# A change to a kernel

A Trainium2 kernel in raw Bass. Each change is traced through the code before it is run; then its result is given, and at the end why.

## The inputs

From the reference program:

~~~python
kernel_name = 'mk_rec_standalone_d1_rec_r8_9eeb9f'
~~~

The reference program's inputs, by name, type and shape:

~~~text
r_dx: float32 [512, 13]
r_sx: int32 [512, 26]
L0_rec_emb_table: float32 [26, 12500, 64]
L0_rec_att_w_W: float32 [64, 64]
L0_rec_att_w_b: float32 [64]
L0_rec_att_d_W: float32 [64, 1]
L0_rec_att_d_b: float32 [1]
L0_rec_bn_gamma: float32 [77]
L0_rec_bn_beta: float32 [77]
L0_rec_w1: float32 [77, 256]
L0_rec_b1: float32 [256]
L0_rec_w2: float32 [256, 128]
L0_rec_b2: float32 [128]
L0_rec_w3: float32 [128, 64]
L0_rec_b3: float32 [64]
L0_rec_wf: float32 [64, 1]
L0_rec_bf: float32 [1]
~~~

## The kernel

This version passes the check below. Parts that the changes do not touch are left out, as marked.

~~~python
import concourse.bass as bass
# ... lines 2 to 8 stand in the diff
AX = mybir.AxisListType
B, F, V, D, A, ND = 512, 26, 12500, 64, 64, 13
H1, H2, H3 = 256, 128, 64
FEA = D + ND
EPS = 1e-5
H, C, K, T = 2, 4, 16, 4
BH = B // H
Q = 32
NDELTA = F // 2 - 1
# ... lines 18 to 31 stand in the diff
    with ExitStack() as ctx:
        def sb(name, shape, dt=F32):
            return ctx.enter_context(nc.sbuf_tensor(name, shape, dt))
        def ps(name, shape):
            return ctx.enter_context(nc.psum_tensor(name, shape, F32))
# ... lines 37 to 43 stand in the diff
        w1_sb = sb("w1_sb", [FEA, H1])
        w2_sb = sb("w2_sb", [128, H1 // 128, H2])
# ... lines 46 to 51 left out
        gamma_sb = sb("gamma_sb", [FEA, 1])
        beta_sb = sb("beta_sb", [FEA, 1])
        eps_sb = sb("eps_sb", [FEA, 1])
        dx_rows = sb("dx_rows", [128, T, FEA])
        sx_raw = sb("sx_raw", [128, C, F], I32)
        field_base = sb("field_base", [128, F], I32)
        sx_wrap = sb("sx_wrap", [128, C, F])
        sx_pos = sb("sx_pos", [128, C, F])
# ... lines 60 to 83 stand in the diff
        bn_tmp = sb("bn_tmp", [FEA, 5])
        feat_n = sb("feat_n", [FEA, B])
        h1 = sb("h1", [128, H1 // 128, B])
# ... lines 87 to 99 stand in the diff
        att_loaded = sem("att_loaded")
        dense_loaded = sem("dense_loaded")
# ... lines 102 to 119 stand in the diff
        max_step = sem("max_step")
        exp_done = sem("exp_done")
        inv_done = sem("inv_done")
        skew_done = sem("skew_done")
        fold_done = sem("fold_done")
        diag_ready = sem("diag_ready")
        compact_ready = sem("compact_ready")
        spread_ready = sem("spread_ready")
        g_ready = sem("g_ready")
# ... lines 129 to 134 stand in the diff
        neg_mean = sem("neg_mean")
        std_done = sem("std_done")
# ... lines 137 to 141 left out
        l3_done = [sem(f"l3_done{h}") for h in range(H)]
        h3_ready = [sem(f"h3_ready{h}") for h in range(H)]
# ... lines 144 to 191 stand in the diff
            sp.dma_start(w3_sb[:, :], w3).then_inc(dense_loaded, 16)
            sp.dma_start(wf_sb[:, :], wf).then_inc(dense_loaded, 16)
            for m in range(H1 // 128):
                sp.dma_start(b1_sb[:, m:m + 1],
                             b1[m * 128:(m + 1) * 128].rearrange("(p n) -> p n", n=1)).then_inc(dense_loaded, 16)
            sp.dma_start(b2_sb[:, :], b2.rearrange("(p n) -> p n", n=1)).then_inc(dense_loaded, 16)
            sp.dma_start(b3_sb[:, :], b3.rearrange("(p n) -> p n", n=1)).then_inc(dense_loaded, 16)
# ... lines 199 to 219 stand in the diff
        @block.gpsimd
        def _(pool):
            nc.gpsimd.iota(field_base[:, :], pattern=[[V, F]], base=0, channel_multiplier=0).then_inc(consts_made, 1)
            nc.gpsimd.memset(ident[:, :], 0.0).then_inc(consts_made, 1)
            nc.gpsimd.memset(eps_sb[:, :], EPS).then_inc(consts_made, 1)
# ... lines 225 to 374 stand in the diff
                    nc.tensor.matmul(z_ps[:, 2 * h + m, 0:BH], w1_sb[:, m * 128:(m + 1) * 128],
                                     feat_n[:, h * BH:(h + 1) * BH], start=True, stop=True).then_inc(l1_done[h], 1)
            for h in range(H):
                for m in range(H1 // 128):
                    pe.wait_ge(h1_ready[h][m], 1)
                    mm = nc.tensor.matmul(l2_ps[h][:, 0:BH], w2_sb[:, m, :], h1[:, m, h * BH:(h + 1) * BH],
                                          start=(m == 0), stop=(m == H1 // 128 - 1))
                mm.then_inc(l2_done[h], 1)
            for h in range(H):
                pe.wait_ge(h2_ready[h], 1)
                nc.tensor.matmul(l3_ps[h][0:H3, 0:BH], w3_sb[:, :], h2[:, h * BH:(h + 1) * BH],
                                 start=True, stop=True).then_inc(l3_done[h], 1)
            for h in range(H):
                pe.wait_ge(h3_ready[h], 1)
                nc.tensor.matmul(z_ps[0:1, h, 0:BH], wf_sb[:, :], h3[:, h * BH:(h + 1) * BH],
# ... lines 390 to 447 stand in the diff
            def relu_bias(dst, src, bias, ready):
                nc.scalar.activation(dst, src, ACT.Relu, bias=bias, scale=1.0).then_inc(ready, 1)
            for h in range(H):
                act.wait_ge(l1_done[h], 1)
                relu_bias(h1[:, 0, h * BH:(h + 1) * BH], z_ps[:, 2 * h, 0:BH], b1_sb[:, 0:1], h1_ready[h][0])
            act.wait_ge(l2_done[1], 1)
            relu_bias(h2[:, BH:B], l2_ps[1][:, 0:BH], b2_sb[:, :], h2_ready[1])
            act.wait_ge(l3_done[1], 1)
            relu_bias(h3[:, BH:B], l3_ps[1][0:H3, 0:BH], b3_sb[:, :], h3_ready[1])
            for h in range(H):
                act.wait_ge(logit_done[h], 1)
                nc.scalar.activation(prob[:, :].rearrange("a (n h c) -> a h n c", h=H, c=C)[:, h],
                                     z_ps[0:1, h, 0:BH].rearrange("a (n c) -> a n c", c=C), ACT.Sigmoid,
# ... lines 461 to 469 stand in the diff
            nc.vector.tensor_scalar(sx_wrap[:, :, :], sx_raw[:, :, :], 0.0, float(V), ALU.is_lt, ALU.mult).then_inc(rows_step, 1)
            dve.wait_ge(rows_step, 1)
# ... lines 472 to 476 left out
            nc.vector.tensor_tensor(rows_f[:, :, 0:F], sx_clip[:, :, :], base.broadcast_to([128, C, F]),
                                    ALU.add).then_inc(rows_step, 1)
# ... lines 479 to 537 stand in the diff
                half = bass.AP(base.tensor, base.offset + F // 2, [part, [FW + 1, F // 2]])
# ... lines 539 to 620 stand in the diff
            dve.wait_ge(std_done, 1)
            dve.wait_ge(dense_loaded, N_DENSE)
            nc.vector.reciprocal(bn_tmp[:, 1:2], bn_tmp[:, 0:1]).then_inc(bn_step, 1)
            dve.wait_ge(bn_step, 2)
            nc.vector.tensor_tensor(bn_tmp[:, 2:3], bn_tmp[:, 1:2], gamma_sb[:, :], ALU.mult).then_inc(bn_step, 1)
            nc.vector.tensor_scalar(bn_tmp[:, 3:4], bn_mv[:, 0:1], -1.0, None, ALU.mult).then_inc(neg_mean, 1)
            dve.wait_ge(neg_mean, 1)
            dve.wait_ge(bn_step, 3)
            nc.vector.scalar_tensor_tensor(out=bn_tmp[:, 4:5], in0=bn_tmp[:, 2:3], scalar=bn_tmp[:, 3:4],
                                           in1=beta_sb[:, :], op0=ALU.mult, op1=ALU.add).then_inc(bn_step, 1)
            dve.wait_ge(bn_step, 4)
            for h in range(H):
                nc.vector.tensor_scalar(feat_n[:, h * BH:(h + 1) * BH], feat[:, h * BH:(h + 1) * BH], bn_tmp[:, 2:3],
                                        bn_tmp[:, 4:5], ALU.mult, ALU.add).then_inc(feat_n_ready[h], 1)
            def relu_bias(dst, src, bias, ready):
                nc.vector.tensor_scalar(dst, src, bias, 0.0, ALU.add, ALU.max).then_inc(ready, 1)
            for h in range(H):
                dve.wait_ge(l1_done[h], 2)
                relu_bias(h1[:, 1, h * BH:(h + 1) * BH], z_ps[:, 2 * h + 1, 0:BH], b1_sb[:, 1:2], h1_ready[h][1])
            dve.wait_ge(l2_done[0], 1)
            relu_bias(h2[:, 0:BH], l2_ps[0][:, 0:BH], b2_sb[:, :], h2_ready[0])
# ... lines 642 to 646 left out
def kernel(**inputs):
# ... lines 648 to 652 left out
    for name in _INS:
        a = np.ascontiguousarray(inputs[name])
        arrays[f"in_{name}"] = a
        args.append(nc.dram_tensor(f"in_{name}", a.shape, mybir.dt.from_np(a.dtype), kind="ExternalInput").ap())
    args.append(nc.dram_tensor("out_prob", (B,), F32, kind="ExternalOutput").ap())
# ... lines 658 to 660 left out
~~~

## The check

Each version is built for the chip and then run in the instruction-level simulator with its race detector on. The run must end, and the outputs must be finite and agree with the reference within bounds. A version can fail by a data race, a semaphore race, a deadlock, NaN or inf, wrong values, a read of memory that it has not written, or a refusal by the build. The simulator fills memory that was never written with NaN and refuses most reads of bytes that still belong to an earlier tile.

## Change 1, to the kernel above

~~~diff
--- before.py
+++ after.py
@@ -2,7 +2,6 @@
 from concourse import mybir
 from contextlib import ExitStack
 F32 = mybir.dt.float32
-F32R = mybir.dt.float32r
 I32 = mybir.dt.int32
 ALU = mybir.AluOpType
 ACT = mybir.ActivationFunctionType
@@ -18,14 +17,18 @@
 NFULL = NDELTA * F
 NPAIR = F * (F - 1) // 2
 FW = F + NDELTA
-U = K // 2
-OPENING = 2
-PROD_RING, RING = 8, 4
-NB = 4
-KB = K // NB
-SPLIT = (1, 5, 7, 9, 11, 13, 15)
-SPLIT_FROM = 9
-NP2 = NPAIR + NPAIR % 2
+NU = T * K // 2
+X = 2 * C
+CS = NPAIR + 1
+UC = C * CS
+ROUNDS = ((0, 436), (436, 436), (872, 432))
+NR = len(ROUNDS)
+PROD_RING, HID_RING = 3, 2
+BLOCKS = ((0, 8), (8, 16), (16, 24), (24, 28), (28, 32))
+LAST = len(BLOCKS) - 1
+NQ = NU // 2
+BATCH = 2 * 2 * C
+FIRST_ROWS = 32
 assert T * K * H * C == B and C * Q == 128 and H * D == 128 and NFULL + F // 2 == NPAIR
 def afm_kernel(nc, dx, sx, table, att_w, att_wb, att_d, att_db, gamma, beta,
                w1, b1, w2, b2, w3, b3, wf, bf, out):
@@ -37,7 +40,7 @@
         def sem(name):
             return ctx.enter_context(nc.semaphore(name))
         ident = sb("ident", [128, 128])
-        att_w_diag = sb("att_w_diag", [128, 128])
+        att_w2 = sb("att_w2", [128, A])
         att_bias = sb("att_bias", [128, 1])
         att_d_slide = sb("att_d_slide", [128, 2 * (K - 1) + Q])
         score_bias = sb("score_bias", [128, 1])
@@ -60,24 +63,18 @@
         sx_clip = sb("sx_clip", [128, C, F])
         rows_f = sb("rows_f", [128, C, Q])
         rows_all = sb("rows_all", [128, 128], I32)
-        rows_now = sb("rows_now", [128, K * H], I32)
-        emb = sb("emb", [128, K, H, D])
-        emb_keep = sb("emb_keep", [128, K, H, D])
-        emb_t = sb("emb_t", [128, T * K, C, FW])
-        prod = sb("prod", [128, PROD_RING, C, NPAIR])
-        hid = sb("hid", [128, RING, C, NPAIR])
-        att_w_high = sb("att_w_high", [128, 128], F32R)
-        att_w_low = sb("att_w_low", [128, 128], F32R)
-        prod_high = sb("prod_high", [128, RING, C, NP2], F32R)
-        prod_low = sb("prod_low", [128, RING, C, NP2], F32R)
+        emb = sb("emb", [128, T * K, H, D])
+        emb_t = sb("emb_t", [128, NU, X, FW])
+        prod = sb("prod", [128, PROD_RING, X, CS])
+        hid = sb("hid", [128, HID_RING, H, UC])
         neg_max = sb("neg_max", [128, 2])
         expd = sb("expd", [128, NPAIR])
         denom = sb("denom", [128, 2])
         att_skew = sb("att_skew", [128, F, FW])
         att_compact = sb("att_compact", [128, F, Q])
         att_diag = sb("att_diag", [128, Q, C, F])
-        pooled_i = sb("pooled_i", [128, 2, KB * C, F])
-        pooled = sb("pooled", [128, T * K * C])
+        pooled_i = sb("pooled_i", [128, 2, BATCH, F])
+        pooled = sb("pooled", [128, BH])
         feat = sb("feat", [FEA, B])
         bn_raw = sb("bn_raw", [FEA, T * H, 6])
         bn_mv = sb("bn_mv", [FEA, 2])
@@ -87,13 +84,11 @@
         h2 = sb("h2", [H2, B])
         h3 = sb("h3", [H3, B])
         prob = sb("prob", [1, B])
-        credit = sb("credit", [1, 4])
-        z_ps = ps("z_ps", [128, C, 512])
+        z_ps = ps("z_ps", [128, 4, 512])
         s_ps = ps("s_ps", [128, 512])
-        tr_ps = ps("tr_ps", [128, 512])
         g_ps = ps("g_ps", [128, 512])
-        x_ps = ps("x_ps", [128, 512])
-        l2_ps, l3_ps = (g_ps, tr_ps), (x_ps, s_ps)
+        tr_ps = [ps(f"tr_ps{i}", [128, 512]) for i in range(2)]
+        l2_ps, l3_ps = (g_ps, tr_ps[0]), (tr_ps[1], s_ps)
         sx_loaded = sem("sx_loaded")
         consts_made = sem("consts_made")
         zeros_made = sem("zeros_made")
@@ -102,18 +97,10 @@
         rows_step = sem("rows_step")
         rows_turned = sem("rows_turned")
         rows_ready = sem("rows_ready")
-        rows_here = sem("rows_here")
-        gathered = [sem(f"gathered{u}") for u in range(U)]
-        kept = [sem(f"kept{u}") for u in range(U)]
-        first_gathered = [sem(f"first_gathered{u}") for u in range(OPENING)]
-        first_turned = sem("first_turned")
-        first_emb_t_ready = sem("first_emb_t_ready")
+        gathered = [sem(f"gathered{u}") for u in range(NU)]
         turned = sem("turned")
         emb_t_ready = sem("emb_t_ready")
         prod_ready = sem("prod_ready")
-        w_split = sem("w_split")
-        high_ready = sem("high_ready")
-        low_ready = sem("low_ready")
         z_ready = sem("z_ready")
         hid_ready = sem("hid_ready")
         scored = sem("scored")
@@ -129,6 +116,7 @@
         g_used = sem("g_used")
         pooled_done = sem("pooled_done")
         dx_turned = sem("dx_turned")
+        dx_ready = sem("dx_ready")
         feat_ready = sem("feat_ready")
         stats_done = sem("stats_done")
         bn_step = sem("bn_step")
@@ -144,48 +132,43 @@
         logit_done = [sem(f"logit_done{h}") for h in range(H)]
         prob_ready = sem("prob_ready")
         stored = sem("stored")
-        POOL_ROUNDS, LAST_POOL_ROUNDS, OWN_POOL_ROUNDS = [4, 6, 8, 10], [4, 5, 6, 7], [15]
-        PART_ROUNDS = K // 2
-        PART_BATCHES = NB // 2
-        HIGH_HALF = (0, 1)
-        MAX_AT, POOL_LATER, LOW_LATER = 3, 4, 2
-        DIAG_ROUNDS, OWN_DIAG_ROUNDS = [2, 3], [12, 13]
-        OWN_EXP, OWN_MAX = 2, 4
-        WARM_GATHER, WARM_PRODUCT, WARM_SOFTMAX, WARM_NORM = 10, 5, 16, 18
+        WARM_GATHER, WARM_SOFTMAX, WARM_NORM = 12, 16, 18
         N_ATT, N_DENSE = 16 * 7, 16 * 13
-        TURNS = {2 * u - 5: u for u in range(3, U + 3)}
-        FIRST_TURNS = {2: 2, 4: 3, 5: 4, 6: 5, 8: 6, 9: 7, 11: 8, 13: 9, 15: 10}
-        def to_turn(k, first, last):
-            unit = (FIRST_TURNS if first else TURNS).get(k)
-            return None if unit is None or (last and unit >= U) else divmod(unit, U)
-        def is_split(t, k):
-            return k in SPLIT and not (isinstance(t, int) and t == 0 and k < SPLIT_FROM)
-        def split_count(t, k):
-            unsplit = sum(1 for early in SPLIT if early < SPLIT_FROM)
-            return t * len(SPLIT) + (SPLIT.index(k) + 1 - unsplit)
-        def landed(t, u):
-            return (t + 1) * 64 - 32 if u < OPENING else (t + 1) * 64
-        def blocks(engine, body):
-            body(0, True, False)
-            with engine.Fori(1, T - 1) as t:
-                body(t, False, False)
-            body(T - 1, False, True)
-        def spread_diagonal(engine, c, copy):
-            engine.wait_ge(compact_ready, T + 1)
-            quad, rows = slice(Q * c, Q * (c + 1)), slice(PART_ROUNDS * H, Q)
-            copy(att_diag[quad, rows, c, :].rearrange("p m i -> p i m"),
-                 att_compact[quad, :, rows]).then_inc(spread_ready, 1)
+        TURN_AT = {1: (0, 1), 2: (1, 1), 30: (29, 1), 31: (30, 1)}
+        for v in range(3, 30):
+            TURN_AT[v] = (v - 1, 0)
+        def turns_at(u, place):
+            return [v for v in range(1, NU) if TURN_AT[v] == (u, place)]
+        def block_of(u):
+            return next(b for b, (lo, hi) in enumerate(BLOCKS) if lo <= u < hi)
+        def block_ended(u):
+            return next((b for b, (_, hi) in enumerate(BLOCKS) if hi == u), None)
+        POOL_AT = {}
+        for b in range(LAST):
+            lo, hi = BLOCKS[b]
+            for i, q in enumerate(range(lo // 2, hi // 2)):
+                POOL_AT.setdefault(min(hi + 4 + i, NU - 1), []).append(q)
+        EARLY_Q = BLOCKS[LAST][0] // 2
+        G_BANK = {EARLY_Q - 1: tr_ps[1][:, :], EARLY_Q: z_ps[:, 0, :], EARLY_Q + 1: z_ps[:, 1, :]}
+        def g_bank(q):
+            return G_BANK.get(q, g_ps[:, :])
+        def diag_piece(copy, b, c, ready):
+            units = BLOCKS[b][1] - BLOCKS[b][0]
+            quad, m = slice(Q * c, Q * (c + 1)), 4 * units
+            copy(att_diag[quad, 0:m, c, :], att_compact[quad, :, 0:m].rearrange("p i m -> p m i")).then_inc(ready, 1)
         block = ctx.enter_context(nc.Block())
         @block.sync
         def _(sp):
             sp.dma_start(sx_raw[:, :, :], sx.rearrange("(g c) f -> g c f", c=C)).then_inc(sx_loaded, 16)
-            sp.wait_ge(zeros_made, 2)
             for h in range(H):
                 p = h * D
-                sp.dma_start(att_w_diag[p:p + D, h * A:(h + 1) * A], att_w).then_inc(att_loaded, 16)
+                sp.dma_start(att_w2[p:p + D, :], att_w).then_inc(att_loaded, 16)
+                sp.dma_start(att_bias[p:p + D, :], att_wb.rearrange("(a n) -> a n", n=1)).then_inc(att_loaded, 16)
+            sp.wait_ge(zeros_made, 1)
+            for h in range(H):
+                p = h * D
                 sp.dma_start(att_d_slide[p:p + D, 2 * (K - 1) + h:2 * (K - 1) + h + 1],
                              att_d).then_inc(att_loaded, 16)
-                sp.dma_start(att_bias[p:p + D, :], att_wb.rearrange("(a n) -> a n", n=1)).then_inc(att_loaded, 16)
             sp.dma_start(score_bias[:, :], att_db.partition_broadcast(128)).then_inc(att_loaded, 16)
             sp.dma_start(w1_sb[:, :], w1).then_inc(dense_loaded, 16)
             sp.dma_start(w2_sb[:, :, :], w2.rearrange("(m p) n -> p m n", p=128)).then_inc(dense_loaded, 16)
@@ -199,21 +182,10 @@
             sp.dma_start(bf_sb[:, :], bf.rearrange("(p n) -> p n", n=1)).then_inc(dense_loaded, 16)
             sp.dma_start(gamma_sb[:, :], gamma.rearrange("(p n) -> p n", n=1)).then_inc(dense_loaded, 16)
             sp.dma_start(beta_sb[:, :], beta.rearrange("(p n) -> p n", n=1)).then_inc(dense_loaded, 16)
-            sp.wait_ge(zeros_made, 3)
+            sp.wait_ge(zeros_made, 2)
             for hh in range(2):
                 sp.dma_start(dx_rows[:, 2 * hh:2 * hh + 2, D:FEA],
                              dx.rearrange("(t p) n -> p t n", p=128)[:, 2 * hh:2 * hh + 2, :]).then_inc(dense_loaded, 16)
-            def body(t, first, last):
-                for u in range(U):
-                    if first:
-                        sp.wait_ge(turned, u + 1)
-                    else:
-                        sp.wait_ge(g_ready, (t - 1) * NB + (u // (U // NB) + 1))
-                    if last:
-                        sp.wait_ge(turned, t * U + (u + 1))
-                    sp.dma_start(emb_keep[:, 2 * u:2 * u + 2, :, :],
-                                 emb[:, 2 * u:2 * u + 2, :, :]).then_inc(kept[u], 16)
-            blocks(sp, body)
             sp.wait_ge(prob_ready, H)
             sp.dma_start(out.rearrange("(a n) -> a n", a=1), prob[:, :]).then_inc(stored, 16)
             sp.wait_ge(stored, 16)
@@ -225,150 +197,116 @@
             pool.wait_ge(consts_made, 3)
             nc.gpsimd.affine_select(out=ident[:, :], in_=ident[:, :], compare_op=ALU.not_equal, fill=1.0,
                                     base=0, pattern=[[-1, 128]], channel_multiplier=1).then_inc(consts_made, 1)
-            def body(t, first, last):
-                if first:
-                    pool.wait_ge(rows_ready, 1)
-                else:
-                    for u in range(U):
-                        pool.wait_ge(gathered[u], landed(t - 1, u))
-                    pool.wait_ge(rows_ready, 2)
-                    pool.wait_ge(kept[0], t * 16)
-                    nc.gpsimd.tensor_copy(rows_now[:, :], rows_all[:, bass.ds(t * (K * H), K * H)]).then_inc(rows_here, 16)
-                    pool.wait_ge(rows_ready, 2)
-                    pool.wait_ge(rows_here, t * 16)
-                for k in range(K):
-                    u = k // 2
-                    if not first and k % 2 == 0 and k > 0:
+            for n in range(T * K):
+                for h in range(H):
+                    g = n * H + h
+                    if g == 0:
+                        pool.wait_ge(rows_ready, 1)
+                    elif g == FIRST_ROWS:
                         pool.wait_ge(rows_ready, 2)
-                        pool.wait_ge(kept[u], t * 16)
-                    for h in range(H):
-                        nc.gpsimd.indirect_dma_start(
-                            emb[:, k, h, :], None, table.rearrange("f v d -> (f v) d"),
-                            bass.IndirectOffsetOnAxis(ap=rows_now[:, k * H + h:k * H + h + 1], axis=0),
-                        ).then_inc(first_gathered[u] if first and k % 2 == 0 and u < OPENING else gathered[u], 16)
-            blocks(pool, body)
+                    nc.gpsimd.indirect_dma_start(
+                        emb[:, n, h, :], None, table.rearrange("f v d -> (f v) d"),
+                        bass.IndirectOffsetOnAxis(ap=rows_all[:, g:g + 1], axis=0),
+                    ).then_inc(gathered[n // 2], 16)
         @block.tensor
         def _(pe):
-            def turn(t, u):
-                pe.wait_ge(gathered[u], landed(t, u))
-                pe.wait_ge(emb_t_ready, (t * U + u) * 2)
-                for j in range(2):
-                    last = nc.tensor.transpose(tr_ps[:, j * 128:(j + 1) * 128],
-                                               emb[:, 2 * u + j, :, :].rearrange("p h d -> p (h d)"), ident[:, :])
+            def turn(v):
+                pe.wait_ge(gathered[v], 2 * H * 16)
+                if v >= 2:
+                    pe.wait_ge(prod_ready, (v - 1) * 2)
+                for kk in range(2):
+                    last = nc.tensor.transpose(tr_ps[v % 2][:, kk * 128:(kk + 1) * 128],
+                                               emb[:, 2 * v + kk, :, :].rearrange("p h d -> p (h d)"), ident[:, :])
                 last.then_inc(turned, 1)
-            def turn_first(u):
-                pe.wait_ge(first_gathered[u], 32)
-                if u > 0:
-                    pe.wait_ge(first_emb_t_ready, u * 2)
-                nc.tensor.transpose(x_ps[:, 0:128], emb[:, 2 * u, :, :].rearrange("p h d -> p (h d)"),
-                                    ident[:, :]).then_inc(first_turned, 1)
-            def turn_second(u):
-                pe.wait_ge(gathered[u], landed(0, u))
-                if u > 0:
-                    pe.wait_ge(emb_t_ready, u * 2)
-                nc.tensor.transpose(tr_ps[:, 128:256], emb[:, 2 * u + 1, :, :].rearrange("p h d -> p (h d)"),
-                                    ident[:, :]).then_inc(turned, 1)
-            def hidden(t, k):
-                n = t * K + k
-                if is_split(t, k):
-                    pe.wait_ge(low_ready, split_count(t, k))
+            def hidden(u, r):
+                n, (lo, width) = u * NR + r, ROUNDS[r]
+                if r == 0:
+                    pe.wait_ge(prod_ready, (u + 1) * 2)
+                if n >= 2:
+                    pe.wait_ge(hid_ready, n - 1)
+                cols = prod[:, u % PROD_RING, :, :].rearrange("p (k c) n -> p k (c n)", k=2)
+                for h in range(H):
+                    rows = slice(h * D, (h + 1) * D)
+                    for kk in range(2):
+                        mm = nc.tensor.matmul(z_ps[kk * A:(kk + 1) * A, 2 * (n % 2) + h, 0:width], att_w2[rows, :],
+                                              cols[rows, kk, lo:lo + width], start=True, stop=True)
+                mm.then_inc(z_ready, 1)
+            def scores(u, h):
+                b = block_of(u)
+                lo, hi = BLOCKS[b]
+                if h == 0:
+                    pe.wait_ge(hid_ready, (u + 1) * NR)
+                    if u == lo and b > 0:
+                        pe.wait_ge(exp_done, b)
+                w = 2 * (u - lo) + h
+                for c in range(C):
+                    mm = nc.tensor.matmul(s_ps[Q * c:Q * (c + 1), 0:NPAIR],
+                                          att_d_slide[:, 2 * (K - 1 - w):2 * (K - 1 - w) + Q],
+                                          hid[:, u % HID_RING, h, c * CS:c * CS + NPAIR],
+                                          start=(u == lo and h == 0), stop=(u == hi - 1 and h == 1))
+                if h == 1:
+                    mm.then_inc(scored, 1)
+            def pool_batch(q):
+                b = block_of(2 * q)
+                lo = BLOCKS[b][0]
+                if b == LAST:
+                    pe.wait_ge(spread_ready, C)
                 else:
-                    pe.wait_ge(prod_ready, (n + 1) * 2)
-                for c in range(C):
-                    if c % 2 == 0 and not (isinstance(t, int) and t * K + k == 0):
-                        pe.wait_ge(hid_ready, n * 2 + (c // 2 - 1))
-                    if is_split(t, k):
-                        high, low = prod_high[:, k % RING, c, :], prod_low[:, k % RING, c, :]
-                        nc.tensor.matmul(z_ps[:, c, 0:NP2], att_w_low[:, :], high, start=True, stop=False)
-                        nc.tensor.matmul(z_ps[:, c, 0:NP2], att_w_high[:, :], low, start=False, stop=False)
-                        mm = nc.tensor.matmul(z_ps[:, c, 0:NP2], att_w_high[:, :], high, start=False, stop=True)
-                    else:
-                        mm = nc.tensor.matmul(z_ps[:, c, 0:NPAIR], att_w_diag[:, :], prod[:, k % PROD_RING, c, 0:NPAIR],
-                                              start=True, stop=True)
-                    if c % 2 == 1:
-                        mm.then_inc(z_ready, 1)
-            def scores(t, k):
-                n = t * K + k
-                pe.wait_ge(hid_ready, (n + 1) * 2)
-                if k == 0 and not (isinstance(t, int) and t == 0):
-                    pe.wait_ge(exp_done, t)
-                parts = isinstance(t, int) and t == T - 1
-                if parts and k == PART_ROUNDS:
-                    pe.wait_ge(feat_ready, 2)
-                for c in range(C):
-                    mm = nc.tensor.matmul((x_ps if parts and k >= PART_ROUNDS else s_ps)[Q * c:Q * (c + 1), 0:NPAIR],
-                                          att_d_slide[:, 2 * (K - 1 - k):2 * (K - 1 - k) + Q],
-                                          hid[:, k % RING, c, :],
-                                          start=(k == 0 or (parts and k == PART_ROUNDS)),
-                                          stop=(k == K - 1 or (parts and k == PART_ROUNDS - 1)))
-                mm.then_inc(scored, 1)
-            def pool_batch(t, q, bank):
-                if bank is not g_ps:
-                    pe.wait_ge(spread_ready, C)
+                    pe.wait_ge(diag_ready, (b + 1) * C)
+                if 0 < q < EARLY_Q - 1:
+                    pe.wait_ge(g_used, q)
                 elif q == 0:
-                    pe.wait_ge(diag_ready, (t + 1) * C + 2)
-                for u in range(q * (U // NB), (q + 1) * (U // NB)):
-                    pe.wait_ge(kept[u], (t + 1) * 16)
-                if bank is g_ps:
-                    pe.wait_ge(g_used, t * NB + (q + 2))
-                for j in range(KB):
-                    k = q * KB + j
+                    pe.wait_ge(dx_ready, 1)
+                elif q == EARLY_Q - 1:
+                    pe.wait_ge(prod_ready, NU * 2)
+                for j in range(4):
+                    n = 4 * q + j
                     for h in range(H):
-                        mm = nc.tensor.matmul(bank[D * h:D * (h + 1), j * C * F:(j + 1) * C * F],
-                                              emb_keep[:, k, h, :],
-                                              att_diag[:, k * H + h, :, :].rearrange("p c i -> p (c i)"),
+                        m = 4 * (n // 2 - lo) + 2 * h + n % 2
+                        mm = nc.tensor.matmul(g_bank(q)[D * h:D * (h + 1), j * C * F:(j + 1) * C * F],
+                                              emb[:, n, h, :],
+                                              att_diag[:, m, :, :].rearrange("p c i -> p (c i)"),
                                               start=True, stop=True)
                 mm.then_inc(g_ready, 1)
-            def turn_dx():
-                pe.wait_ge(dense_loaded, N_DENSE)
-                pe.wait_ge(first_emb_t_ready, OPENING * 2)
-                for t in range(T):
-                    mm = nc.tensor.transpose(x_ps[0:FEA, t * 128:(t + 1) * 128], dx_rows[:, t, :], ident[:, :])
-                mm.then_inc(dx_turned, 1)
             def keep_warm(n, bank):
                 for _ in range(n):
                     nc.tensor.matmul(bank[:, 0:128], ident[:, :], ident[:, :], start=True, stop=True)
             pe.wait_ge(consts_made, 4)
             pe.wait_ge(rows_step, 5)
-            nc.tensor.transpose(x_ps[:, 0:128], rows_f[:, :, :].rearrange("p c j -> p (c j)"),
+            nc.tensor.transpose(tr_ps[1][:, 0:128], rows_f[:, :, :].rearrange("p c j -> p (c j)"),
                                 ident[:, :]).then_inc(rows_turned, 1)
-            keep_warm(WARM_GATHER, g_ps)
+            keep_warm(WARM_GATHER, z_ps[:, 0, :])
+            pe.wait_ge(dense_loaded, N_DENSE)
+            for t in range(T):
+                mm = nc.tensor.transpose(g_ps[0:FEA, t * 128:(t + 1) * 128], dx_rows[:, t, :], ident[:, :])
+            mm.then_inc(dx_turned, 1)
+            keep_warm(WARM_GATHER, z_ps[:, 0, :])
             pe.wait_ge(rows_ready, 2)
-            turn_first(0)
-            keep_warm(WARM_PRODUCT, g_ps)
-            turn_second(0)
+            turn(0)
             pe.wait_ge(att_loaded, N_ATT)
-            def body(t, first, last):
-                for k in range(K):
-                    hidden(t, k)
-                    if first and k in (0, 1):
-                        turn_first(1) if k == 0 else turn_second(1)
-                    if k % 2 == 0 and k > 0:
-                        scores(t, k - 2)
-                        scores(t, k - 1)
-                    elif k == 0 and not first:
-                        scores(t - 1, K - 2)
-                        scores(t - 1, K - 1)
-                    unit = to_turn(k, first, last)
-                    if unit:
-                        turn(t + unit[0], unit[1])
-                    pool_rounds = LAST_POOL_ROUNDS if last else POOL_ROUNDS
-                    if not first and k in pool_rounds:
-                        pool_batch(t - 1, pool_rounds.index(k), g_ps)
-                    if last and k in OWN_POOL_ROUNDS:
-                        pool_batch(t, OWN_POOL_ROUNDS.index(k), g_ps)
-                    if first and k == K // 2 - 2:
-                        turn_dx()
-            blocks(pe, body)
-            scores(T - 1, K - 2)
-            scores(T - 1, K - 1)
-            pe.wait_ge(emb_t_ready, T * U * 2)
-            for q in range(len(OWN_POOL_ROUNDS), PART_BATCHES):
-                pool_batch(T - 1, q, g_ps)
-            keep_warm(WARM_SOFTMAX, tr_ps)
-            for q in range(PART_BATCHES, NB):
-                pool_batch(T - 1, q, z_ps[:, q, :])
-            keep_warm(WARM_NORM, tr_ps)
+            for u in range(NU):
+                late = u > 0 and block_ended(u) is None and u - 1 in [lo for lo, _ in BLOCKS]
+                for v in turns_at(u, 0):
+                    turn(v)
+                hidden(u, 0)
+                for v in turns_at(u, 1):
+                    turn(v)
+                if u > 0 and not late:
+                    scores(u - 1, 0)
+                hidden(u, 1)
+                if u > 0:
+                    scores(u - 1, 0 if late else 1)
+                hidden(u, 2)
+                if late:
+                    scores(u - 1, 1)
+                for q in POOL_AT.get(u, ()):
+                    pool_batch(q)
+            scores(NU - 1, 0)
+            scores(NU - 1, 1)
+            keep_warm(WARM_SOFTMAX, tr_ps[0])
+            for q in range(EARLY_Q, NQ):
+                pool_batch(q)
+            keep_warm(WARM_NORM, tr_ps[0])
             for h in range(H):
                 pe.wait_ge(feat_n_ready[h], 1)
                 for m in range(H1 // 128):
@@ -390,58 +328,58 @@
                                  start=True, stop=True).then_inc(logit_done[h], 1)
         @block.scalar
         def _(act):
-            def exponentials(s, bank):
-                act.wait_ge(max_step, (s + 1) * 2)
-                act.wait_ge(skew_done, s * 2 + 2)
-                nc.scalar.activation(expd[:, :], bank[:, 0:NPAIR], ACT.Exp, bias=neg_max[:, 1:2], scale=1.0,
-                                     accum_out=denom[:, 0:1]).then_inc(exp_done, 1)
-            def spread(t, u):
-                act.wait_ge(turned, t * U + (u + 1))
-                src = tr_ps[:, 0:2 * 128].rearrange("p (x j) -> p x j", j=Q)
-                dst = emb_t[:, bass.ds(t * K + 2 * u, 2), :, :].rearrange("p n c j -> p (n c) j")
+            def spread(v):
+                act.wait_ge(turned, v + 1)
+                src = tr_ps[v % 2][:, 0:X * Q].rearrange("p (x j) -> p x j", j=Q)
+                dst = emb_t[:, v, :, :]
                 nc.scalar.copy(dst[:, :, 0:Q], src).then_inc(emb_t_ready, 1)
                 nc.scalar.copy(dst[:, :, Q:FW], src[:, :, Q - F:FW - F]).then_inc(emb_t_ready, 1)
-            def diagonal(s, c):
+            def relu(u, r):
+                n, (lo, width) = u * NR + r, ROUNDS[r]
+                if r == 0 and u >= HID_RING:
+                    act.wait_ge(scored, u - (HID_RING - 1))
+                act.wait_ge(z_ready, n + 1)
+                nc.scalar.activation(hid[:, u % HID_RING, :, lo:lo + width],
+                                     z_ps[:, 2 * (n % 2):2 * (n % 2) + 2, 0:width], ACT.Relu,
+                                     bias=att_bias[:, :], scale=1.0).then_inc(hid_ready, 1)
+            def exponentials(b):
+                act.wait_ge(max_step, (b + 1) * 2)
+                if b > 0:
+                    act.wait_ge(skew_done, b * 2)
+                nc.scalar.activation(expd[:, :], s_ps[:, 0:NPAIR], ACT.Exp, bias=neg_max[:, 1:2], scale=1.0,
+                                     accum_out=denom[:, 0:1]).then_inc(exp_done, 1)
+            def diagonal(b, c):
                 if c == 0:
-                    act.wait_ge(compact_ready, s + 1)
-                    act.wait_ge(g_used, s * NB + 2)
-                quad = slice(Q * c, Q * (c + 1))
-                nc.scalar.copy(att_diag[quad, :, c, :].rearrange("p m i -> p i m"),
-                               att_compact[quad, :, :]).then_inc(diag_ready, 1)
-            def high_part(t, k):
-                act.wait_ge(prod_ready, (t * K + (k + 1)) * 2)
-                nc.scalar.copy(prod_high[:, k % RING, :, 0:NPAIR], prod[:, k % PROD_RING, :, 0:NPAIR]).then_inc(high_ready, 1)
+                    act.wait_ge(compact_ready, b + 1)
+                    act.wait_ge(zeros_made, 5)
+                    if b > 0:
+                        act.wait_ge(g_ready, BLOCKS[b][0] // 2)
+                diag_piece(nc.scalar.copy, b, c, diag_ready)
             nc.scalar.preload_act_table(ACT.Exp)
-            def body(t, first, last):
-                if first:
-                    act.wait_ge(att_loaded, N_ATT)
-                for k in range(K):
-                    n = t * K + k
-                    if not (first and k < RING):
-                        act.wait_ge(scored, n - (RING - 1))
-                    for half in range(2):
-                        act.wait_ge(z_ready, n * 2 + (half + 1))
-                        nc.scalar.activation(hid[:, k % RING, 2 * half:2 * half + 2, :],
-                                             z_ps[:, 2 * half:2 * half + 2, 0:NPAIR], ACT.Relu,
-                                             bias=att_bias[:, :], scale=1.0).then_inc(hid_ready, 1)
-                        if not first and k == 1 and half == 0:
-                            exponentials(t - 1, s_ps)
-                        if last and k == PART_ROUNDS + OWN_EXP and half == 0:
-                            exponentials(t, s_ps)
-                        ahead = divmod(k + 2, K)
-                        if half == (0 if last and k + 3 == K else HIGH_HALF[k % 2]) and not (last and ahead[0]) and is_split(t + ahead[0], ahead[1]):
-                            high_part(t + ahead[0], ahead[1])
-                    for i in range(2):
-                        if not first and k in DIAG_ROUNDS:
-                            diagonal(t - 1, DIAG_ROUNDS.index(k) * 2 + i)
-                        if last and k in OWN_DIAG_ROUNDS:
-                            diagonal(t, OWN_DIAG_ROUNDS.index(k) * 2 + i)
-                    unit = to_turn(k, first, last)
-                    if unit:
-                        spread(t + unit[0], unit[1])
-            blocks(act, body)
-            exponentials(T, x_ps)
-            spread_diagonal(act, C - 1, nc.scalar.copy)
+            spread(0)
+            act.wait_ge(att_loaded, N_ATT)
+            for u in range(NU):
+                ended = {i: block_ended(u - i) for i in (1, 2, 3)}
+                for v in turns_at(u, 0):
+                    spread(v)
+                relu(u, 0)
+                for v in turns_at(u, 1):
+                    spread(v)
+                if ended[1] is not None:
+                    exponentials(ended[1])
+                relu(u, 1)
+                for i in (2, 3):
+                    if ended[i] is not None:
+                        diagonal(ended[i], 2 * (i - 2))
+                relu(u, 2)
+                for i in (2, 3):
+                    if ended[i] is not None:
+                        diagonal(ended[i], 2 * (i - 2) + 1)
+            exponentials(LAST)
+            act.wait_ge(compact_ready, LAST + 1)
+            act.wait_ge(g_ready, EARLY_Q)
+            for c in range(C // 2):
+                diag_piece(nc.scalar.copy, LAST, c, spread_ready)
             act.wait_ge(bn_step, 1)
             nc.scalar.activation(bn_tmp[:, 0:1], bn_mv[:, 1:2], ACT.Sqrt, bias=eps_sb[:, :], scale=1.0).then_inc(std_done, 1)
             nc.scalar.preload_act_table(ACT.Sigmoid)
@@ -461,9 +399,7 @@
                                      bias=bf_sb[:, :], scale=1.0).then_inc(prob_ready, 1)
         @block.vector
         def _(dve):
-            for i, credited in enumerate((g_used, skew_done, pooled_done, diag_ready)):
-                nc.vector.memset(credit[:, i:i + 1], 0.0).then_inc(credited, 2)
-            for tile in (att_w_diag[:, :], att_d_slide[:, :], dx_rows[:, :, 0:D], att_skew[:, :, :]):
+            for tile in (att_d_slide[:, :], dx_rows[:, :, 0:D], att_skew[:, :, :]):
                 nc.vector.memset(tile, 0.0).then_inc(zeros_made, 1)
             dve.wait_ge(sx_loaded, 16)
             dve.wait_ge(consts_made, 1)
@@ -479,59 +415,36 @@
             nc.vector.tensor_tensor(rows_f[:, :, F:Q], sx_clip[:, :, 0:Q - F],
                                     base[:, :, 0:Q - F].broadcast_to([128, C, Q - F]), ALU.add).then_inc(rows_step, 1)
             dve.wait_ge(rows_turned, 1)
-            nc.vector.tensor_copy(rows_now[:, :], x_ps[:, 0:K * H]).then_inc(rows_ready, 1)
-            nc.vector.tensor_copy(rows_all[:, :], x_ps[:, 0:128]).then_inc(rows_ready, 1)
+            nc.vector.tensor_copy(rows_all[:, 0:FIRST_ROWS], tr_ps[1][:, 0:FIRST_ROWS]).then_inc(rows_ready, 1)
+            nc.vector.tensor_copy(rows_all[:, FIRST_ROWS:128], tr_ps[1][:, FIRST_ROWS:128]).then_inc(rows_ready, 1)
+            nc.vector.memset(prod[:, :, :, NPAIR:CS], 0.0).then_inc(zeros_made, 1)
             nc.vector.memset(att_diag[:, :, :, :], 0.0).then_inc(zeros_made, 1)
-            def spread_first(u):
-                dve.wait_ge(first_turned, u + 1)
-                src = x_ps[:, 0:128].rearrange("p (c j) -> p c j", j=Q)
-                nc.vector.tensor_copy(emb_t[:, 2 * u, :, 0:Q], src).then_inc(first_emb_t_ready, 1)
-                nc.vector.tensor_copy(emb_t[:, 2 * u, :, Q:FW], src[:, :, Q - F:FW - F]).then_inc(first_emb_t_ready, 1)
-            def spread_second(u):
-                dve.wait_ge(turned, u + 1)
-                src = tr_ps[:, 128:256].rearrange("p (c j) -> p c j", j=Q)
-                nc.vector.tensor_copy(emb_t[:, 2 * u + 1, :, 0:Q], src).then_inc(emb_t_ready, 1)
-                nc.vector.tensor_copy(emb_t[:, 2 * u + 1, :, Q:FW], src[:, :, Q - F:FW - F]).then_inc(emb_t_ready, 1)
-            def products(t, k):
-                n = t * K + k
-                opening = isinstance(t, int) and t == 0 and k < 2 * OPENING
-                if opening and k % 2 == 0:
-                    dve.wait_ge(first_emb_t_ready, k + 2)
-                elif opening or k % 2 == 0:
-                    dve.wait_ge(emb_t_ready, (t * U + (k // 2 + 1)) * 2)
-                if not (isinstance(t, int) and t * K + k < PROD_RING):
-                    dve.wait_ge(z_ready, (n - (PROD_RING - 1)) * 2)
-                e = emb_t[:, bass.ds(n, 1), :, :].rearrange("p n c j -> p (n c) j")
-                row = list(e.ap)
-                part, step_c = row[0], row[1]
-                left = bass.AP(e.tensor, e.offset, [part, step_c, [0, NDELTA], [1, F]])
-                right = bass.AP(e.tensor, e.offset + 1, [part, step_c, [1, NDELTA], [1, F]])
-                slot = prod[:, k % PROD_RING, :, :]
-                nc.vector.tensor_tensor(slot[:, :, 0:NFULL].rearrange("p c (s i) -> p c s i", i=F), left, right,
+            def products(v):
+                dve.wait_ge(emb_t_ready, (v + 1) * 2)
+                if v >= PROD_RING:
+                    dve.wait_ge(z_ready, (v - PROD_RING + 1) * NR)
+                t = tr_ps[v % 2][:, :]
+                left = bass.AP(t.tensor, t.offset, [list(t.ap)[0], [Q, X], [0, NDELTA], [1, F]])
+                e = emb_t[:, v, :, :]
+                right = bass.AP(e.tensor, e.offset + 1, [list(e.ap)[0], [FW, X], [1, NDELTA], [1, F]])
+                slot = prod[:, v % PROD_RING, :, :]
+                nc.vector.tensor_tensor(slot[:, :, 0:NFULL].rearrange("p x (s i) -> p x s i", i=F), left, right,
                                         ALU.mult).then_inc(prod_ready, 1)
-                nc.vector.tensor_tensor(slot[:, :, NFULL:NPAIR], e[:, :, 0:F // 2], e[:, :, F // 2:F],
-                                        ALU.mult).then_inc(prod_ready, 1)
-            def split_weights():
-                dve.wait_ge(att_loaded, N_ATT)
-                nc.vector.tensor_copy(att_w_high[:, :], att_w_diag[:, :]).then_inc(w_split, 1)
-                for part in (prod_high, prod_low):
-                    nc.vector.memset(part[:, :, :, NPAIR:NP2].bitcast(F32), 0.0).then_inc(w_split, 1)
-                dve.wait_ge(w_split, 1)
-                nc.vector.tensor_tensor(att_w_low[:, :], att_w_diag[:, :], att_w_high[:, :], ALU.subtract).then_inc(w_split, 1)
-            def low_part(t, k):
-                dve.wait_ge(high_ready, split_count(t, k))
-                nc.vector.tensor_tensor(prod_low[:, k % RING, :, 0:NPAIR], prod[:, k % PROD_RING, :, :],
-                                        prod_high[:, k % RING, :, 0:NPAIR], ALU.subtract).then_inc(low_ready, 1)
-            def maxima(s, rounds, bank):
-                dve.wait_ge(scored, rounds)
-                nc.vector.tensor_reduce(neg_max[:, 0:1], bank[:, 0:NPAIR], AX.X, ALU.max, negate=True).then_inc(max_step, 1)
-                dve.wait_ge(max_step, s * 2 + 1)
+                nc.vector.tensor_tensor(slot[:, :, NFULL:NPAIR],
+                                        t[:, 0:X * Q].rearrange("p (x j) -> p x j", j=Q)[:, :, 0:F // 2],
+                                        e[:, :, F // 2:F], ALU.mult).then_inc(prod_ready, 1)
+            def maxima(b):
+                dve.wait_ge(scored, BLOCKS[b][1])
+                nc.vector.tensor_reduce(neg_max[:, 0:1], s_ps[:, 0:NPAIR], AX.X, ALU.max, negate=True).then_inc(max_step, 1)
+                dve.wait_ge(max_step, b * 2 + 1)
                 nc.vector.scalar_tensor_tensor(out=neg_max[:, 1:2], in0=neg_max[:, 0:1], scalar=score_bias[:, :],
                                                in1=score_bias[:, :], op0=ALU.subtract, op1=ALU.add).then_inc(max_step, 1)
-            def weights(s):
-                dve.wait_ge(exp_done, s + 1)
+            def weights(b):
+                dve.wait_ge(exp_done, b + 1)
                 nc.vector.reciprocal(denom[:, 1:2], denom[:, 0:1]).then_inc(inv_done, 1)
-                dve.wait_ge(inv_done, s + 1)
+                dve.wait_ge(inv_done, b + 1)
+                if b > 0:
+                    dve.wait_ge(compact_ready, b)
                 base = att_skew[:, :, :]
                 part = list(base.ap)[0]
                 full = bass.AP(base.tensor, base.offset + 1, [part, [1, NDELTA], [FW + 1, F]])
@@ -539,82 +452,66 @@
                 nc.vector.tensor_scalar(full, expd[:, 0:NFULL].rearrange("p (s i) -> p s i", i=F),
                                         denom[:, 1:2], None, ALU.mult).then_inc(skew_done, 1)
                 nc.vector.tensor_scalar(half, expd[:, NFULL:NPAIR], denom[:, 1:2], None, ALU.mult).then_inc(skew_done, 1)
-                dve.wait_ge(skew_done, (s + 1) * 2 + 2)
+                dve.wait_ge(skew_done, (b + 1) * 2)
                 lo = Q - NDELTA
                 nc.vector.tensor_copy(att_skew[:, lo:F, Q - F:FW - F], att_skew[:, lo:F, Q:FW]).then_inc(fold_done, 1)
-            def compact(s):
-                dve.wait_ge(fold_done, s + 1)
-                dve.wait_ge(diag_ready, s * C + 2)
+            def compact(b):
+                dve.wait_ge(fold_done, b + 1)
+                if b > 0:
+                    dve.wait_ge(diag_ready, b * C)
                 nc.vector.transpose(att_compact[:, :, :], att_skew[:, :, 0:Q]).then_inc(compact_ready, 1)
-            def pooling(t, q, bank):
-                dve.wait_ge(g_ready, t * NB + (q + 1))
-                dve.wait_ge(pooled_done, t * NB + (q + 1))
-                e = emb_t[:, bass.ds(t * K + q * KB, KB), :, 0:F].rearrange("p n c j -> p (n c) j")
-                nc.vector.tensor_tensor(pooled_i[:, q % 2, :, :], bank[:, 0:KB * C * F].rearrange("p (x i) -> p x i", i=F), e,
+            def pooling(q):
+                dve.wait_ge(g_ready, q + 1)
+                if q >= 2:
+                    dve.wait_ge(pooled_done, q - 1)
+                e = emb_t[:, 2 * q:2 * q + 2, :, 0:F].rearrange("p u x j -> p (u x) j")
+                nc.vector.tensor_tensor(pooled_i[:, q % 2, :, :],
+                                        g_bank(q)[:, 0:BATCH * F].rearrange("p (x i) -> p x i", i=F), e,
                                         ALU.mult).then_inc(g_used, 1)
-                dve.wait_ge(g_used, t * NB + (q + 3))
-                nc.vector.tensor_reduce(pooled[:, bass.ds(t * (K * C) + q * (KB * C), KB * C)], pooled_i[:, q % 2, :, :],
+                dve.wait_ge(g_used, q + 1)
+                nc.vector.tensor_reduce(pooled[:, q * BATCH:(q + 1) * BATCH], pooled_i[:, q % 2, :, :],
                                         AX.X, ALU.add).then_inc(pooled_done, 1)
+            feat_h = feat[:, :].rearrange("p (h n) -> p h n", h=H)
+            GROUP = BH // T
             def statistics(t):
-                dve.wait_ge(pooled_done, (t + 1) * NB + 2)
-                cols = bass.ds(t * (K * C), K * C)
+                dve.wait_ge(pooled_done, (t + 1) * NQ // T)
+                cols = slice(t * GROUP, (t + 1) * GROUP)
                 for h in range(H):
                     nc.vector.tensor_copy(feat_h[0:D, h, cols], pooled[h * D:(h + 1) * D, cols]).then_inc(feat_ready, 1)
-                dve.wait_ge(feat_ready, (t + 1) * H + 2)
+                dve.wait_ge(dx_ready, 1)
+                dve.wait_ge(feat_ready, (t + 1) * H)
                 for h in range(H):
-                    last = nc.vector.bn_stats(bn_raw[:, bass.ds(t * H + h, 1), :].rearrange("p a s -> p (a s)"), feat_h[:, h, cols])
-                    last.then_inc(stats_done, 1)
-            feat_h = feat[:, :].rearrange("p (h n) -> p h n", h=H)
-            def body(t, first, last):
-                pool_rounds = LAST_POOL_ROUNDS if last else POOL_ROUNDS
-                for k in range(K):
-                    if first and k < 2 * OPENING:
-                        spread_first(k // 2) if k % 2 == 0 else spread_second(k // 2)
-                    before = divmod(k - LOW_LATER, K)
-                    parted = not (first and k < LOW_LATER) and is_split(t + before[0], before[1])
-                    hurry = last and k + 1 == K
-                    if parted and hurry:
-                        low_part(t + before[0], before[1])
-                    products(t, k)
-                    if parted and not hurry:
-                        low_part(t + before[0], before[1])
-                    if first:
-                        if k == 2:
-                            split_weights()
-                        elif k == K - 4:
-                            dve.wait_ge(dx_turned, 1)
-                            nc.vector.tensor_copy(feat[D:FEA, :].rearrange("p (h n c) -> p h n c", h=H, c=C),
-                                                  x_ps[D:FEA, :].rearrange("p (n h c) -> p h n c", h=H, c=C)).then_inc(feat_ready, 2)
-                        continue
-                    if k == MAX_AT:
-                        maxima(t - 1, t * K, s_ps)
-                    if k == MAX_AT + 1:
-                        weights(t - 1)
-                        compact(t - 1)
-                    if k - POOL_LATER in pool_rounds:
-                        pooling(t - 1, pool_rounds.index(k - POOL_LATER), g_ps)
-                    if k - POOL_LATER - 1 == pool_rounds[-1] and not last:
-                        statistics(t - 1)
-                    if last and k == PART_ROUNDS + OWN_MAX:
-                        maxima(t, t * K + PART_ROUNDS, s_ps)
-                    if last and k == PART_ROUNDS + OWN_MAX + 1:
-                        weights(t)
-                        compact(t)
-            blocks(dve, body)
-            for k in range(K - LOW_LATER, K):
-                if is_split(T - 1, k):
-                    low_part(T - 1, k)
-            statistics(T - 2)
-            for q in range(len(OWN_POOL_ROUNDS)):
-                pooling(T - 1, q, g_ps)
-            maxima(T, T * K, x_ps)
-            dve.wait_ge(diag_ready, T * C + 2)
-            weights(T)
-            compact(T)
-            for c in range(C - 1):
-                spread_diagonal(dve, c, nc.vector.tensor_copy)
-            for q in range(len(OWN_POOL_ROUNDS), NB):
-                pooling(T - 1, q, g_ps if q < PART_BATCHES else z_ps[:, q, :])
+                    nc.vector.bn_stats(bn_raw[:, t * H + h, :], feat_h[:, h, cols]).then_inc(stats_done, 1)
+            dve.wait_ge(dx_turned, 1)
+            nc.vector.tensor_copy(feat[D:FEA, :].rearrange("p (h n c) -> p h n c", h=H, c=C),
+                                  g_ps[D:FEA, :].rearrange("p (n h c) -> p h n c", h=H, c=C)).then_inc(dx_ready, 1)
+            dve.wait_ge(zeros_made, 4)
+            products(0)
+            for u in range(NU):
+                if u + 1 < NU:
+                    products(u + 1)
+                if block_ended(u) is not None:
+                    maxima(block_ended(u))
+                if block_ended(u - 1) is not None:
+                    weights(block_ended(u - 1))
+                    compact(block_ended(u - 1))
+                for q in POOL_AT.get(u - 1, ()):
+                    pooling(q)
+                    if q % (NQ // T) == NQ // T - 1:
+                        statistics(q // (NQ // T))
+            for q in POOL_AT[NU - 1]:
+                pooling(q)
+                if q % (NQ // T) == NQ // T - 1:
+                    statistics(q // (NQ // T))
+            maxima(LAST)
+            weights(LAST)
+            compact(LAST)
+            dve.wait_ge(compact_ready, LAST + 1)
+            dve.wait_ge(g_ready, EARLY_Q)
+            for c in range(C // 2, C):
+                diag_piece(nc.vector.tensor_copy, LAST, c, spread_ready)
+            for q in range(EARLY_Q, NQ):
+                pooling(q)
             statistics(T - 1)
             dve.wait_ge(stats_done, T * H)
             nc.vector.bn_aggr(bn_mv[:, :], bn_raw[:, :, :].rearrange("p t s -> p (t s)")).then_inc(bn_step, 1)
~~~

### Trace

1. The diff in order.
   - Constants: U, NB, SPLIT and similar go; NU=32, X=8, CS=326, UC=1304, ROUNDS, BLOCKS, EARLY_Q=14 come.
   - Buffers: att_w2 replaces att_w_diag; emb holds all 64 rounds; emb_t is per unit; prod (3 slots) and hid (2 slots) are resized; the F32R parts, emb_keep and rows_now go.
   - PSUM: z_ps 4 banks, s_ps, g_ps, tr_ps[0] and tr_ps[1]; x_ps goes.
   - Semaphores: kept, first_*, w_split, high/low and the credits go; dx_ready comes.
   - Schedule tables: TURN_AT, POOL_AT, G_BANK, diag_piece.
   - SP: attention loads reordered. Pool: unrolled gathers from rows_all.
   - PE, ACT and DVE: bodies rewritten from blocks over t to straight loops over 32 units.

2. Shapes. NPAIR=325 and CS=326, so UC=1304=436+436+432, each at most 512 fp32 in a bank. The unwritten column 325 of prod is read by `cols[rows, kk, lo:lo + width]`. It is set by `nc.vector.memset(prod[:, :, :, NPAIR:CS], 0.0)`, the fourth zeros_made, and DVE waits for 4 before products(0). That read is covered.

3. Space. The large tiles per partition are emb 32768, emb_t 38912, prod 31296, hid 20864 and att_diag 13312 bytes, about 137 KB, against roughly 208 KiB usable. The rest are small. No shortage.

4. SP counts. att_loaded receives 2+2+2+1=7 DMAs, which matches N_ATT=16*7. att_d_slide is the first memset and its loads wait zeros_made 1; dx_rows is the second and its load waits 2. Consistent.

5. Gathers and tr_ps[1]. Does turn(1) overwrite row numbers that DVE still copies from tr_ps[1]? Gather g=0 needs only rows_ready 1, so gathered[1] alone would not protect it. PE itself has `pe.wait_ge(rows_ready, 2)` before turn(0), and that closes it.

6. Do the two row tiles of hidden meet in one bank? h selects the row half and also the bank `2 * (n % 2) + h`; kk selects output partitions, not the bank. The Trainium skill on PSUM states that different row tiles must not write one bank at once, while column tiles may share it. Here the row halves use separate banks. Reuse of a bank pair waits hid_ready n-1, which means relu n-2 is done.

7. tr_ps reuse. turn(v) waits prod_ready (v-1)*2, so products(v-2), the last DVE readers of that bank, are complete. DVE waits emb_t_ready (v+1)*2 before reading, so ACT's two copies of that bank are done. Each DVE product takes one PSUM input and one SBUF input, as the skill's limit of one PSUM tensor requires.

8. Rings. products(v) waits z_ready (v-2)*3, the end of hidden(v-3), the former user of the slot. relu(u,0) waits scored u-1, the end of scores(u-2). At u=31 that is scored 30, supplied in PE iteration 30.

9. Score rows. w=2*(u-lo)+h places att_d on row 2w for kk=0 and 2w+1 for kk=1, giving 4*(u-lo)+2h+kk. pool_batch uses `m = 4 * (n // 2 - lo) + 2 * h + n % 2`, the same row.

10. Pool schedule, from `POOL_AT.setdefault(min(hi + 4 + i, NU - 1), []).append(q)`.
   - b=0: q 0-3 at units 12-15.
   - b=1: q 4-7 at 20-23.
   - b=2: lo=16, hi=24, q 8,9,10,11 at 28,29,30,31.
   - b=3: lo=24, hi=28, q 12 and 13 both at 31.
   PE runs `pool_batch(q)` at the end of iteration u, after hidden(u, 2). g_ready rises by one per batch.

11. ACT's diagonal waits, `act.wait_ge(g_ready, BLOCKS[b][0] // 2)` for b>0. It is issued when ended[2]=b, at u=hi+2, after relu(u, 1) and before relu(u, 2).
   - b=1: u=18, needs 4; q=3 ran at PE unit 15. Met.
   - b=2: u=26, needs 8; q=7 ran at unit 23. Met.
   - b=3: hi=28, u=30, needs 24//2=12. That needs q=11, which PE issues at the end of unit 31.

12. Can PE reach q=11 while ACT stands in diagonal(3, 0) at u=30? ACT has then completed relu(30,1), number 30*3+1=91, so hid_ready is 92. At the end of unit 30 PE issues q=10, so g_ready can reach 11.
   - In unit 31, hidden(31,0) has n=93 and waits hid_ready 92: met.
   - late is false at 31, since 30 is no block start. scores(30, 0) comes next: `pe.wait_ge(hid_ready, (u + 1) * NR)` asks (30+1)*3=93.
   - The 93rd increment is relu(30,2), which ACT issues after the diagonal call.
   So PE waits for ACT's relu(30,2), and ACT waits for PE's q=11.

13. Could another engine break the cycle? hid_ready is incremented only by relu on ACT, and g_ready only by pool_batch on PE. No credit memset remains for either. The skill states that ScalarE's queue is strict FIFO, so relu(30,2) cannot pass the blocked diagonal; PE's waits stand in its own program order, and only LDWEIGHTS may be pulled ahead. The cycle holds on every schedule.

14. Does ACT arrive there at all? exponentials(3) at u=28 needs maxima(3): scored 28 comes from scores(27,1) in PE unit 28, which needs only hid_ready 84. compact(3) on DVE needs diag_ready 12, which b=2's pieces supply at u=26 and 27. Batches 8 to 10 wait on diag_ready 12 and on g_used, which DVE's pooling in the following unit supplies. The path to unit 30 is open.

15. Remaining places. s_ps reuse waits exp_done b. att_skew is rewritten only after compact_ready b, att_compact only after diag_ready b*C. g_ps first use by batch 0 waits dx_ready. No race appears before unit 30.

16. The operands in the printed lines look legal and earlier accesses are ordered. The forecast is a certain stall near the end of the unit loop: ACT in diagonal(3, 0) waiting for g_ready 12 and PE in scores(30, 0) waiting for hid_ready 93, a deadlock.

Verdict before the run: it deadlocks (chance of passing: 3 in 100).

### Result

The version deadlocked.

~~~text
DeadlockException: Deadlock detected!
simulate(): machine quiescent with 43 timeline(s) still parked — deadlock:
  core 0 I-1520: parked on SemWait { wait: SyncWait { sync_type: semaphore, id: 144, ant_name: Some("hid_ready"), wait_mode: sem_ge_imm, wait_value: Some(93), wait_reg: None }, receive_overhead_ns: 29 }
  core 0 I-1998: parked on SemWait { wait: SyncWait { sync_type: semaphore, id: 154, ant_name: Some("g_ready"), wait_mode: sem_ge_imm, wait_value: Some(12), wait_reg: None }, receive_overhead_ns: 8 }
[cut]
~~~

## Trying a fix

Steps 11 to 13 of the trace found this cycle. I-1520, parked on `hid_ready` 93, is PE in scores(30, 0); I-1998, parked on `g_ready` 12, is ACT in diagonal(3, 0). Batch 11 has to be issued one unit earlier, at PE unit 30.

~~~diff
--- before.py
+++ after.py
@@ -148,5 +148,5 @@
             lo, hi = BLOCKS[b]
             for i, q in enumerate(range(lo // 2, hi // 2)):
-                POOL_AT.setdefault(min(hi + 4 + i, NU - 1), []).append(q)
+                POOL_AT.setdefault(min(hi + 3 + i, NU - 1), []).append(q)
         EARLY_Q = BLOCKS[LAST][0] // 2
         G_BANK = {EARLY_Q - 1: tr_ps[1][:, :], EARLY_Q: z_ps[:, 0, :], EARLY_Q + 1: z_ps[:, 1, :]}
~~~

Batches 8 to 11 move to units 27 to 30, so `g_ready` 12 needs nothing after relu(30, 1). Batch 8 needs `diag_ready` 12, which ACT supplies at the end of unit 27 from matmuls already issued. DVE follows the same table: pooling(10) in its unit 30 frees `g_ps` for batch 11, and needs only spread(31), which precedes the diagonal. All guards on reuse stay. A data race that the stall hid in the tail remains the main risk. Chance of passing: 85 in 100.

The patched version passed the check.

The run confirms that moving the batches one unit earlier opens the cycle; this cures the fault, with every guard kept. A chip did not run it. It gives up a unit of slack after the diagonal pieces. Not "has to be issued": moving diagonal(3, 0), with the pieces behind it, to after relu(31, 0) would also open the cycle (not run). Piece 0 alone must not move, because only c == 0 carries the `g_ready` wait. Not "needs only spread(31)": pooling(10) also waits `g_ready` 11. The message names no engine; DVE's pooling(11) waits `g_ready` 12 too.

## Why change 1 failed

The rule comes from the code: a wait holds back everything behind it in its engine's program order, so a guard's count must not depend on work queued behind it. The Trainium skill on TensorE says ScalarE is strict FIFO and only LDWEIGHTS is pulled ahead on TensorE, so a chip would hang too (not run). Before the change, `LAST_POOL_ROUNDS` 4 to 7 put the older batches well ahead of `OWN_DIAG_ROUNDS` 12 and 13.

The trace in hindsight. The forecast was right. Steps 11 and 12 decided it, and both of their numbers stand in the message. Step 14's open path to unit 30 recounts: scored 28 needs `hid_ready` 84, `compact(3)` needs `diag_ready` 12, and batches 8 to 10 bring `g_ready` to 11. One detail is false: step 14 puts exponentials(3) at u=28, but `ended[1]` is `block_ended(u - 1)`, so ACT issues it at u=29; the path to unit 30 stays open all the same.

The failing run stopped before the tail. The patched version ran through it and passed, so no further fault showed there, in the order of batches that the patch gives. Step 3's remark that the other tiles are small takes in left-out lines.

To carry over. When a software-pipelined schedule is rewritten with late consumers of a single buffer, take each overwrite guard's count at every block, the shorter last ones included, find the unit that issues the needed increment, and check that the waits before it do not need work queued behind that guard.
